# A change to a kernel

A Trainium2 kernel in raw Bass. Each change is traced through the code before it is run; then its result is given, and at the end why.

## The inputs

From the reference program:

~~~python
kernel_name = 'mk_metaformer_d1_conv_nchw512_r4_78ee2f'
~~~

The reference program's inputs, by name, type and shape:

~~~text
x: float32 [8, 128, 32, 32]
L0_conv_wq: float32 [128, 128]
L0_conv_bq: float32 [128]
L0_conv_wk: float32 [128, 128]
L0_conv_bk: float32 [128]
L0_conv_wv: float32 [128, 128]
L0_conv_bv: float32 [128]
L0_conv_wo: float32 [128, 128]
L0_conv_bo: float32 [128]
L0_ffn_wg: float32 [128, 16]
L0_ffn_w0: float32 [16, 128, 256]
L0_ffn_w1: float32 [16, 128, 256]
L0_ffn_wo: float32 [16, 256, 128]
~~~

## The kernel

This version passes the check below. Parts that the changes do not touch are left out, as marked.

~~~python
from contextlib import ExitStack
import concourse.bass as bass
from concourse import mybir
F32 = mybir.dt.float32
BF16 = mybir.dt.bfloat16
F16 = mybir.dt.float16
I32 = mybir.dt.int32
U32 = mybir.dt.uint32
ALU = mybir.AluOpType
ACT = mybir.ActivationFunctionType
AX = mybir.AxisListType
P = 128
WS = 8
TPC = 4
CHUNK = TPC * P
RING = 8
HALF = RING // 2
LAG = 4
class Ticks:
    def __init__(self):
        self.base, self.count = 0, 0
    def up(self, n=1):
        self.count += n
        return self.base + self.count
    def now(self):
        return self.base + self.count
def emit(nc, x, wq, bq, wk, bk, wv, bv, wo, bo, wg, w0, w1, w2, out):
    B, C, H, W = x.shape
    E, D, M = w0.shape
    assert C == P and D == P and M == 2 * P and H * W % CHUNK == 0
    GROUPS = 2
    NCH = B * H * W // CHUNK // GROUPS
    NT = NCH * TPC
    PAIRS = 2 * NT * P
    TILES = -(-(PAIRS // P + E - 1) // RING) * RING
    ROUNDS = TILES // RING
    MID = NT * P // 2
    assert MID <= 2048
    STEPS = NCH + LAG
    SPB = H * W // CHUNK
    SCALE = float(C) ** -0.5
    LN_C_EPS, LN_T_EPS = 1e-6, 1e-5
    tn_dram = [nc.dram_tensor(f"normed_{g}", (NT * P, D), F32, kind="Internal").ap() for g in range(GROUPS)]
    y_dram = [nc.dram_tensor(f"expert_rows_{g}", (TILES * P, D), F32, kind="Internal").ap() for g in range(GROUPS)]
    with ExitStack() as ctx:
        def sb(name, shape, dt=F32):
            return ctx.enter_context(nc.sbuf_tensor(name, shape, dt))
        def sem(name):
            return ctx.enter_context(nc.semaphore(name))
# ... lines 50 to 73 left out
        w2_sb = sb("w2_sb", [P, E, 2, D])
        x_sb = sb("x_sb", [P, GROUPS * NCH, CHUNK])
        t_sb = sb("t_sb", [P, GROUPS * NT, D])
        top_v = sb("top_v", [P, NT, 2])
        top_e = sb("top_e", [P, NT, 2])
        gate = sb("gate", [P, 2, GROUPS * NT])
        xw = sb("xw", [P, CHUNK])
        st = sb("st", [P, 2, TPC, 6])
        mv = sb("mv", [P, 2, TPC, 2])
# ... lines 83 to 88 left out
        xnT = sb("xnT", [P, CHUNK])
        q_sb = sb("q_sb", [P, CHUNK])
        k_sb = sb("k_sb", [P, CHUNK])
        vo_sb = sb("vo_sb", [P, TPC, P])
        smax = sb("smax", [P, TPC])
# ... lines 94 to 120 left out
        slot = sb("slot", [P, 2, NT])
        slot_i = sb("slot_i", [P, GROUPS, NT, 2], I32)
        hi_i = sb("hi_i", [P, NT, 2], I32)
        lo_i = sb("lo_i", [P, NT, 2], I32)
# ... lines 125 to 140 left out
        bank = [ctx.enter_context(nc.psum_tensor(f"bank{n}", [P, CHUNK], F32)) for n in range(8)]
        XT, XNT, Q, K, VO, S, PT, Y = bank
        OT, TNT = XT, PT
        LG = Y[:, 0:TPC * E]
        DN = S[:, 0:TPC]
        def by_tile(b):
            return b[:, :].rearrange("p (j n) -> p j n", j=TPC)
        w_in = sem("w_in"); e_in = sem("e_in"); x_in = [sem(f"x_in{n}") for n in range(GROUPS + 2)]
        pool_c = sem("pool_c"); vec = sem("vec")
        wt_ps = sem("wt_ps"); wt_sb = sem("wt_sb"); wvo_ps = sem("wvo_ps"); wvo_sb = sem("wvo_sb")
        xw_ok = sem("xw_ok")
        xt_ps = sem("xt_ps"); x_ok = sem("x_ok");
        stats = sem("stats"); xn_ok = sem("xn_ok")
        xnt_ps = sem("xnt_ps"); xnt_ok = sem("xnt_ok")
        q_ps = sem("q_ps"); k_ps = sem("k_ps"); vo_ps = sem("vo_ps"); qk_ok = sem("qk_ok"); vo_ok = sem("vo_ok")
        s_ps = sem("s_ps"); sc_ok = sem("sc_ok"); p_ok = sem("p_ok")
        pt_ps = sem("pt_ps"); pt_ok = sem("pt_ok")
        dn_ps = sem("dn_ps"); y_ps = sem("y_ps"); den_ok = sem("den_ok"); t_ok = sem("t_ok");
        tn_act = sem("tn_act"); tn_ok = sem("tn_ok"); tn_out = sem("tn_out");
        tnt_ps = sem("tnt_ps"); tnt_ok = sem("tnt_ok")
# ... lines 161 to 163 left out
        sel_ok = sem("sel_ok"); sel_used = sem("sel_used")
        gidx_ok = sem("gidx_ok"); xg_in = [sem(f"xg_in{u}") for u in range(RING)]
        xgt_ps = sem("xgt_ps"); xgt_ok = sem("xgt_ok")
        h_ps = sem("h_ps"); sil_ok = sem("sil_ok"); hid_ok = sem("hid_ok")
        ht_ps = sem("ht_ps"); ht_ok = sem("ht_ok"); ye_ps = sem("ye_ps"); ye_ok = sem("ye_ok")
        y_out = sem("y_out")
        cidx_ok = sem("cidx_ok"); yg_in = [sem(f"yg_in{j}") for j in range(TPC)]
        o_ok = sem("o_ok"); ot_ps = sem("ot_ps"); ot_half = sem("ot_half"); ot_ok = sem("ot_ok"); o_out = sem("o_out")
        NCONST = 14
        block = ctx.enter_context(nc.Block())
        def wait_apart(eng, *waits):
            waits = [(s, v if isinstance(v, int) else eng.to_reg(v)) for s, v in waits]
            eng.wait_ge(pool_c, NCONST)
            for s, v in waits:
                eng.wait_ge(s, v)
        def wait_past(eng, s, v):
            if not (isinstance(v, int) and v <= 0):
                eng.wait_ge(s, v)
        def by_window(a):
            return a.rearrange("c a (s h w k) -> c (a s) w h k", h=WS, w=W // WS, k=WS)
        def conv_steps(eng, g, step, ticks=None):
            def at(i, k):
                return k <= i < NCH + k
            lo = LAG if g > 0 or ticks is not None else LAG + 1
            for i in range(STEPS):
                if i < lo or i >= NCH - 1:
                    step(i, g * NCH + i, [at(i, k) for k in range(LAG + 1)], g > 0 and at(i, 1), g > 0 and at(i, 2))
                elif i == lo:
                    looped(eng, lo, NCH - 1, lambda i: step(i, g * NCH + i, [True] * (LAG + 1), g > 0, g > 0), ticks)
        def looped(eng, lo, hi, body, ticks=None):
            if ticks is None:
                with eng.Fori(lo, hi) as i:
                    body(i)
                return
            ticks.base, ticks.count = ticks.now(), 0
            start = ticks.base
            body(lo)
            per = ticks.count
            with eng.Fori(lo + 1, hi) as i:
                ticks.base, ticks.count = (i - lo) * per + start, 0
                body(i)
                assert ticks.count == per
            ticks.base, ticks.count = start + per * (hi - lo), 0
        @block.sync
        def _(sp):
            x_v = x.rearrange("b c (s h) w -> c b s (h w)", s=SPB)
            x_s = x_sb[:, :, :].rearrange("c (b s) t -> c b s t", s=SPB)
            out_v = out.rearrange("b c (s h) w -> c b s (h w)", s=SPB)
            sp.dma_start(x_s[:, 0, 0, :], x_v[:, 0, 0, :]).then_inc(x_in[0], 16)
            for n, w in enumerate((wq, wk, wo, wv)):
                sp.dma_start(raw[:, n, :], w).then_inc(w_in, 16)
            sp.dma_start(bo_row[:, :], bo.rearrange("(a c) -> a c", a=1)).then_inc(w_in, 16)
            for n, b in enumerate((bq, bk, bv)):
                sp.dma_start(bcols[:, n:n + 1], b.rearrange("(c a) -> c a", a=1)).then_inc(w_in, 16)
            sp.dma_start(x_s[:, 0, 1:SPB, :], x_v[:, 0, 1:SPB, :]).then_inc(x_in[1], 16)
            sp.dma_start(wg_sb[:, :], wg).then_inc(w_in, 16)
            half = B // GROUPS
            sp.dma_start(x_s[:, 1:half, :, :].rearrange("c b s t -> c b (s t)"),
                         x_v[:, 1:half, :, :].rearrange("c b s t -> c b (s t)")).then_inc(x_in[2], 16)
            for g in range(1, GROUPS):
                sp.dma_start(x_s[:, g * half:(g + 1) * half, :, :].rearrange("c b s t -> c b (s t)"),
                             x_v[:, g * half:(g + 1) * half, :, :].rearrange("c b s t -> c b (s t)")
                             ).then_inc(x_in[g + 2], 16)
            sp.dma_start(w01[:, :, 0, :], w0.rearrange("e d m -> d e m")).then_inc(e_in, 16)
            sp.dma_start(w01[:, :, 1, :], w1.rearrange("e d m -> d e m")).then_inc(e_in, 16)
            sp.dma_start(w2_sb[:, :, :, :], w2.rearrange("e (k m) d -> m e k d", k=2)).then_inc(e_in, 16)
            def tn_store(g, n):
                sp.wait_ge(tn_act, n + 1)
                sp.wait_ge(tn_ok, n + 1)
                rows = tn_dram[g].rearrange("(n j p) d -> p n j d", p=P, j=TPC)
                sp.dma_start(rows[:, bass.ds(n - g * NCH, 1), :, :], tn_sb[:, :, :].unsqueeze(1)).then_inc(tn_out, 16)
            def out_store(n):
                wait_apart(sp, (ot_ok, n + 1))
                dst = out.rearrange("b c (s h) w -> c b s (h w)", s=SPB)
                sp.dma_start(dst[:, bass.ds(n // SPB, 1), bass.ds(n % SPB, 1), :],
                             x_sb[:, bass.ds(n, 1), :].unsqueeze(1)).then_inc(o_out, 16)
            def step(g):
                def run(i, n, live, back, turn):
                    if turn:
                        out_store(n - NCH - 2)
                    if live[3]:
                        tn_store(g, n - 3)
                return run
            def y_store(g, r, half):
                n = (g * ROUNDS + r) * 2 + half
                sp.wait_ge(ye_ok, (n + 1) * HALF)
                rows = y_dram[g].rearrange("(r a u p) d -> p r a u d", p=P, a=2, u=HALF)
                sp.dma_start(rows[:, bass.ds(r, 1), half, :, :], ys[:, half:half + 1, :, :]).then_inc(y_out, 16)
                wait_apart(sp, (y_out, (n + 1) * 16))
            def y_round(g):
                def run(r):
                    y_store(g, r, 0)
                    y_store(g, r, 1)
                return run
            for g in range(GROUPS):
                conv_steps(sp, g, step(g))
                looped(sp, 0, ROUNDS, y_round(g))
            looped(sp, (GROUPS - 1) * NCH, GROUPS * NCH, out_store)
            sp.wait_ge(tn_out, GROUPS * NCH * 16)
            sp.wait_ge(y_out, GROUPS * ROUNDS * 32)
            sp.wait_ge(o_out, GROUPS * NCH * 16)
        @block.gpsimd
        def _(pool):
            made = Ticks()
            def make(ins):
                ins.then_inc(pool_c, 1)
                made.up()
            def count(dst, pattern, base_=0, per_partition=0):
                make(pool.iota(dst, pattern, base=base_, channel_multiplier=per_partition,
                               allow_small_or_imprecise_dtypes=True))
            make(pool.memset(ident[:, :], 0.0))
            make(pool.memset(ones_f[:, :], 1.0))
# ... lines 276 to 296 left out
            def gather_half(g, r, half, opening=False):
                n = g * ROUNDS + r
                us = range(half * HALF, (half + 1) * HALF)
                if not opening:
                    for u in us:
                        pool.wait_ge(xg_in[u], n * 16)
                pool.tensor_copy(gidx[:, half, :], src_i[:, bass.ds(r * RING + half * HALF, HALF)]).then_inc(gidx_ok, 1)
                for u in us:
                    free = [] if opening else [(xgt_ps, (n - 1) * RING + u + 1)]
                    wait_apart(pool, (gidx_ok, n * 2 + half + 1), *free)
                    pool.indirect_dma_start(
                        out=xg[:, u, :], out_offset=None, in_=tn_dram[g],
                        in_offset=bass.IndirectOffsetOnAxis(ap=gidx[:, half, u % HALF:u % HALF + 1], axis=0)
                    ).then_inc(xg_in[u], 16)
            def gather_round(g):
                def run(r, opening=False):
                    gather_half(g, r, 0, opening)
                    gather_half(g, r, 1, opening)
                return run
            def gather_back(g):
                def run(i, opening=False):
                    n = g * NCH + i
                    for half in range(2):
                        js = range(half * 2, half * 2 + 2)
                        if not opening:
                            for j in js:
                                pool.wait_ge(yg_in[j], n * 32)
                        pool.tensor_copy(cidx[:, half, :, :],
                                         slot_i[:, g, bass.ds(i * TPC + half * 2, 2), :]).then_inc(cidx_ok, 1)
                        free = [] if opening else [(o_ok, (n - 1) * 2 + half + 1)]
                        wait_apart(pool, (cidx_ok, n * 2 + half + 1), *free)
                        for j in js:
                            for k in range(2):
                                pool.indirect_dma_start(
                                    out=yg[:, j, k, :], out_offset=None, in_=y_dram[g],
                                    in_offset=bass.IndirectOffsetOnAxis(ap=cidx[:, half, j % 2, k:k + 1], axis=0)
                                ).then_inc(yg_in[j], 16)
                return run
            for g in range(GROUPS):
                pool.wait_ge(src_ok, g + 1)
                pool.wait_ge(tn_out, (g + 1) * NCH * 16)
                gather_round(g)(0, opening=(g == 0))
                looped(pool, 1, ROUNDS, gather_round(g))
                pool.wait_ge(y_out, (g + 1) * ROUNDS * 32)
                gather_back(g)(0, opening=(g == 0))
                looped(pool, 1, NCH, gather_back(g))
        @block.tensor
        def _(pe):
            def transposes(dst, srcs, ready):
                for j, s in enumerate(srcs):
                    mm = pe.transpose(dst[:, j * P:(j + 1) * P], s, ident[:, :])
                mm.then_inc(ready, 1)
            tiles = [slice(j * P, (j + 1) * P) for j in range(TPC)]
            pe.wait_ge(pool_c, NCONST)
            pe.wait_ge(w_in, 9 * 16)
            transposes(Q, [raw[:, n, :] for n in range(3)], wt_ps)
            pe.wait_ge(wt_sb, 2)
            pe.matmul(K[:, 0:P], raw[:, 3, :], woT[:, :], start=True, stop=True)
            pe.matmul(K[:, P:2 * P], bv_b[:, :], woT[:, :], start=True, stop=False)
            pe.matmul(K[:, P:2 * P], ones_row[:, :], bo_row[:, :], start=False, stop=True).then_inc(wvo_ps, 1)
            pe.wait_ge(wvo_sb, 4)
            def step(g):
                def run(i, n, live, back, turn):
                    if live[2]:
                        pe.wait_ge(qk_ok, 2 * (n - 1))
                        wait_past(pe, den_ok, n - 2)
                        for t in tiles:
                            mm = pe.matmul(S[:, t], q_sb[:, t], k_sb[:, t], start=True, stop=True)
                        mm.then_inc(s_ps, 1)
                    if live[0]:
                        wait_past(pe, xw_ok, 2 * n + 2)
                        wait_past(pe, x_ok, n)
                        if g > 0:
                            wait_past(pe, ot_ok, (g - 1) * NCH + i - 2)
                        transposes(XT, [xw[:, t] for t in tiles], xt_ps)
                    if live[1]:
                        pe.wait_ge(xn_ok, n)
                        wait_past(pe, xnt_ok, n - 1)
                        transposes(XNT, [xn[:, j, :] for j in range(TPC)], xnt_ps)
                        pe.wait_ge(xnt_ok, n)
                        wait_past(pe, qk_ok, 2 * (n - 1))
                        pe.matmul(Q[:, :], wqT[:, :], xnT[:, :], start=True, stop=True).then_inc(q_ps, 1)
                    if live[2]:
                        pe.wait_ge(p_ok, n - 1)
                        wait_past(pe, tnt_ok, n - 3)
                        transposes(PT, [prob[:, j, :] for j in range(TPC)], pt_ps)
                    if live[1]:
                        pe.matmul(K[:, :], wkT[:, :], xnT[:, :], start=True, stop=True).then_inc(k_ps, 1)
                    if live[2]:
                        pe.wait_ge(pt_ok, n - 1)
                        for j, t in enumerate(tiles):
                            mm = pe.matmul(DN[:, j:j + 1], pT[:, t], ones_f[:, 0:1], start=True, stop=True)
                        mm.then_inc(dn_ps, 1)
                        pe.wait_ge(vo_ok, n - 1)
                        wait_past(pe, lg_ok, n - 3)
                        for j, t in enumerate(tiles):
                            mm = pe.matmul(Y[:, t], pT[:, t], vo_sb[:, j, :], start=True, stop=True)
                        mm.then_inc(y_ps, 1)
                    if live[1]:
                        wait_past(pe, vo_ok, n - 1)
                        for t in tiles:
                            mm = pe.matmul(VO[:, t], xnT[:, t], wvo[:, :], start=True, stop=True)
                        mm.then_inc(vo_ps, 1)
                    if live[3]:
                        pe.wait_ge(tn_act, n - 2)
                        pe.wait_ge(tn_ok, n - 2)
                        pe.wait_ge(pt_ok, n - 1 if live[2] else (g + 1) * NCH)
                        transposes(TNT, [tn_sb[:, j, :] for j in range(TPC)], tnt_ps)
                    if turn:
                        pe.wait_ge(x_ok, n + 1 if live[0] else (g + 1) * NCH)
                        turn_back(n - NCH - 2)
                    if live[3]:
                        pe.wait_ge(tnt_ok, n - 2)
                        pe.wait_ge(t_ok, n - 1 if live[2] else (g + 1) * NCH)
                        wait_past(pe, lg_ok, n - 3)
                        for j, t in enumerate(tiles):
                            mm = pe.matmul(LG[:, j * E:(j + 1) * E], tnT[:, t], wg_sb[:, :], start=True, stop=True)
                        mm.then_inc(lg_ps, 1)
                return run
            def turn_back(n):
                pe.wait_ge(o_ok, 2 * (n + 1))
                transposes(OT, [o2[:, j, :] for j in range(TPC)], ot_ps)
            w01_v = w01[:, :, :, :].rearrange("p e a m -> p (e a m)")
            w2_v = w2_sb[:, :, :, :].rearrange("p e k d -> p (e k d)")
            expert_of = [pe.alloc_register(f"expert_of_tile{u}") for u in range(RING)]
            def load_experts(r, half):
                pe.load(expert_of[half * HALF:(half + 1) * HALF],
                        exp_01[0:1, bass.ds(r * RING + half * HALF, HALF)])
            def expert(u):
                return pe.snap(expert_of[u % RING], min_val=0, max_val=(E - 1) * 2 * M)
            def expert_round(g, r, start=False, end=False):
                n0 = (g * ROUNDS + r) * RING
                def turn_x(u):
                    n = n0 + u
                    pe.wait_ge(xg_in[u % RING], (g * ROUNDS + r + u // RING + 1) * 16)
                    wait_past(pe, xgt_ok, n - 1)
                    pe.transpose(bank[u % 2][:, 0:P], xg[:, u % RING, :], ident[:, :]).then_inc(xgt_ps, 1)
                def hidden(u, at):
                    n = n0 + u
                    pe.wait_ge(xgt_ok, n + 1)
                    wait_past(pe, hid_ok, n - 1)
                    pe.matmul(bank[2 + u % 2][:, :], xgT[:, u % 2, :], w01_v[:, bass.ds(at, 2 * M)],
                              start=True, stop=True).then_inc(h_ps, 1)
                def turn_h(u):
                    n = n0 + u
                    pe.wait_ge(hid_ok, n + 1)
                    wait_past(pe, ht_ok, n - 1)
                    pe.transpose(bank[4 + u % 2][:, 0:P], hid[:, u % 2, 0:P], ident[:, :])
                    pe.transpose(bank[4 + u % 2][:, P:M], hid[:, u % 2, P:M], ident[:, :]).then_inc(ht_ps, 1)
                def down(u, at):
                    n = n0 + u
                    pe.wait_ge(ht_ok, n + 1)
                    wait_past(pe, ye_ok, n - 1)
                    at = at // 2
                    pe.matmul(bank[6 + u % 2][:, 0:D], hT[:, u % 2, 0:P], w2_v[:, bass.ds(at, D)],
                              start=True, stop=False)
                    pe.matmul(bank[6 + u % 2][:, 0:D], hT[:, u % 2, P:M], w2_v[:, bass.ds(at + D, D)],
                              start=False, stop=True).then_inc(ye_ps, 1)
                if start:
                    load_experts(r, 0)
                    turn_x(0)
                for u in range(RING):
                    if not (end and u == RING - 1):
                        turn_x(u + 1)
                    hidden(u, expert(u))
                    if u == 2:
                        load_experts(r, 1)
                    if u == HALF + 2 and not end:
                        load_experts(r + 1, 0)
                    if not (start and u < 2):
                        down(u - 2, expert(u - 2))
                    if not (start and u < 1):
                        turn_h(u - 1)
                if end:
                    down(RING - 2, expert(RING - 2))
                    turn_h(RING - 1)
                    down(RING - 1, expert(RING - 1))
            for g in range(GROUPS):
                conv_steps(pe, g, step(g))
                pe.wait_ge(qk_ok, 2 * (g + 1) * NCH)
                pe.wait_ge(both_ok, g + 1)
                both_v = both[:, :, :].rearrange("p j e -> p (j e)")
                pe.matmul(K[:, :], ones_b[:, :], both_v, start=True, stop=True)
                pe.matmul(Q[:, :], before_b[:, :], both_v, start=True, stop=True).then_inc(rank_ps, 1)
                pe.wait_ge(cnt_ok, g + 1)
                def pick(i, b, first_=False, last=False):
                    pe.wait_ge(sel_ok, g * NT + i + 1)
                    for k in range(2):
                        mm = pe.matmul(K[:, 0:TILES], sel_p[:, b, k, :], sel_t[:, b, k, :],
                                       start=(first_ and k == 0), stop=(last and k == 1))
                    mm.then_inc(sel_used, 1)
                def picks(i2):
                    pick(i2 * 2, 0)
                    pick(i2 * 2 + 1, 1)
                pick(0, 0, first_=True)
                pick(1, 1)
                looped(pe, 1, NT // 2 - 1, picks)
                pick(NT - 2, 0)
                pick(NT - 1, 1, last=True)
                pe.wait_ge(src_ok, g + 1)
                if g == 0:
                    pe.wait_ge(e_in, 3 * 16)
                pe.wait_ge(exp_ok, g + 1)
                pe.wait_ge(ot_ok, g * NCH) if g > 0 else None
                expert_round(g, 0, start=True)
                looped(pe, 1, ROUNDS - 1, lambda r: expert_round(g, r))
                expert_round(g, ROUNDS - 1, end=True)
                pe.wait_ge(ye_ok, (g + 1) * TILES)
            def last_turn(n):
                pe.wait_ge(ot_ok, n)
                turn_back(n)
            looped(pe, (GROUPS - 1) * NCH, GROUPS * NCH, last_turn)
        @block.scalar
        def _(act):
            def out_copy(n):
                act.wait_ge(ot_ps, n + 1)
                dst = by_window(x_sb[:, bass.ds(n, 1), :])
                src = OT[:, :].rearrange("c (s w h k) -> c s w h k", s=CHUNK // W // WS, h=WS, k=WS)
                act.copy(dst[:, 0, :, :, :], src[:, 0, :, :, :]).then_inc(ot_half, 1)
                act.copy(dst[:, 1, :, :, :], src[:, 1, :, :, :]).then_inc(ot_ok, 1)
            def window_order(n):
                src = by_window(x_sb[:, bass.ds(n, 1), :])
                dst = xw[:, :].rearrange("c (s w h k) -> c s w h k", w=W // WS, h=WS, k=WS)
                for s in range(2):
                    act.copy(dst[:, s, :, :, :], src[:, s, :, :, :]).then_inc(xw_ok, 1)
            def step(g):
                def run(i, n, live, back, turn):
                    if live[0]:
                        act.wait_ge(xt_ps, n + 1)
                        act.copy(t_sb[:, bass.ds(n * TPC, TPC), :], by_tile(XT)).then_inc(x_ok, 1)
                        if not (isinstance(i, int) and i == NCH - 1 and g == GROUPS - 1):
                            window_order(n + 1)
                    if live[1]:
                        act.wait_ge(xnt_ps, n)
                        wait_past(act, vo_ps, n - 1)
                        act.copy(xnT[:, :], XNT[:, :]).then_inc(xnt_ok, 1)
                    if live[2]:
                        act.wait_ge(sc_ok, n - 1)
                        wait_past(act, pt_ps, n - 2)
                        h = P // 2
                        act.activation(prob[0:h, :, 0:h], sc[0:h, :, :], ACT.Exp, scale=SCALE)
                        act.activation(prob[h:P, :, h:P], sc[h:P, :, :], ACT.Exp, scale=SCALE).then_inc(p_ok, 1)
                    if live[1]:
                        act.wait_ge(q_ps, n)
                        wait_past(act, s_ps, n - 1)
                        act.activation(q_sb[:, :], Q[:, :], ACT.Identity, bias=bcols[:, 0:1]).then_inc(qk_ok, 1)
                    if live[2]:
                        act.wait_ge(pt_ps, n - 1)
                        wait_past(act, y_ps, n - 2)
                        act.copy(pT[:, :], PT[:, :]).then_inc(pt_ok, 1)
                    if live[1]:
                        act.wait_ge(k_ps, n)
                        act.activation(k_sb[:, :], K[:, :], ACT.Identity, bias=bcols[:, 1:2]).then_inc(qk_ok, 1)
                    if live[3]:
                        m = n - 3
                        used = [] if isinstance(m, int) and m == 0 else [(tnt_ps, m), (tn_out, m * 16)]
                        wait_apart(act, (stats, g * (STEPS - 1) + i + 1), *used)
                        normed(tn_sb, m, 1, range(TPC // 2)).then_inc(tn_act, 1)
                    if live[0]:
                        used = [] if isinstance(n, int) and n == 0 else [(xnt_ps, n)]
                        wait_apart(act, (stats, g * (STEPS - 1) + i + 1), *used)
                        normed(xn, n, 0, range(TPC)).then_inc(xn_ok, 1)
                    if live[3]:
                        act.wait_ge(tnt_ps, n - 2)
                        wait_past(act, lg_ps, n - 3)
                        act.copy(tnT[:, :], TNT[:, :]).then_inc(tnt_ok, 1)
                    if turn:
                        out_copy(n - NCH - 2)
                return run
            def normed(dst, n, k, js):
                for j in js:
                    rows = t_sb[:, bass.ds(n * TPC + j, 1), :].rearrange("p a d -> p (a d)")
                    ins = act.activation(dst[:, j, :], rows, ACT.Identity, bias=nb[:, k, j:j + 1],
                                         scale=rs[:, k, j:j + 1])
                return ins
            def x_copy(n0, u):
                n = n0 + u
                act.wait_ge(xgt_ps, n + 1)
                wait_past(act, h_ps, n - 1)
                act.copy(xgT[:, u % 2, :], bank[u % 2][:, 0:P]).then_inc(xgt_ok, 1)
            def silu(n0, u):
                n = n0 + u
                act.wait_ge(h_ps, n + 1)
                wait_past(act, hid_ok, n - 1)
                act.activation(sil[:, u % 2, :], bank[2 + u % 2][:, 0:M], ACT.Silu).then_inc(sil_ok, 1)
            def expert_round(g, r, start=False, end=False):
                n0 = (g * ROUNDS + r) * RING
                if start:
                    x_copy(n0, 0)
                for u in range(RING):
                    if not (end and u == RING - 1):
                        x_copy(n0, u + 1)
                    silu(n0, u)
            act.wait_ge(x_in[0], 16)
            window_order(0)
            for q in x_in[1:3]:
                act.wait_ge(q, 16)
            for g in range(GROUPS):
                if g + 1 < GROUPS:
                    act.wait_ge(x_in[g + 3], 16)
                conv_steps(act, g, step(g))
                act.wait_ge(dm_ok, g + 1)
                act.activation(ex[:, :], dm[:, :], ACT.Exp).then_inc(ex_ok, 1)
                act.wait_ge(rank_ps, g + 1)
                act.copy(cnt[:, :, :].rearrange("p e j -> p j e"),
                         K[:, :].rearrange("p (j e) -> p j e", e=E)).then_inc(cnt_ok, 1)
                expert_round(g, 0, start=True)
                looped(act, 1, ROUNDS - 1, lambda r: expert_round(g, r))
                expert_round(g, ROUNDS - 1, end=True)
            looped(act, (GROUPS - 1) * NCH, GROUPS * NCH, out_copy)
        @block.vector
        def _(dve):
            tick = Ticks()
            def then(ins):
                ins.then_inc(vec, 1)
                tick.up()
            def settled():
                dve.wait_ge(vec, tick.now())
            def chain(ins):
                then(ins)
                settled()
            dve.wait_ge(pool_c, NCONST)
            then(dve.memset(prob[:, :, :], 0.0))
            dve.wait_ge(w_in, 9 * 16)
            dve.tensor_copy(bv_b[:, :], bcols[:, 2:3].to_broadcast([P, P])).then_inc(wt_sb, 1)
            dve.wait_ge(wt_ps, 1)
            dve.tensor_copy(woT[:, :], Q[:, 2 * P:3 * P]).then_inc(wt_sb, 1)
            dve.tensor_copy(wqT[:, :], Q[:, 0:P]).then_inc(wvo_sb, 1)
            dve.tensor_copy(wkT[:, :], Q[:, P:2 * P]).then_inc(wvo_sb, 1)
# ... lines 626 to 630 left out
            def moments(rows, k):
                for j in range(TPC):
                    then(dve.bn_stats(st[:, k, j, :], rows[j]))
            def aggregate(ks):
                wait_apart(dve, (vec, tick.now()))
                for k in ks:
                    for j in range(TPC):
                        then(dve.bn_aggr(mv[:, k, j, :], st[:, k, j, :]))
            def largest(j):
                then(dve.max(best[:, j, :], LG[:, j * E:(j + 1) * E]))
            def places(j):
                ins = dve.max_index(best_i[:, j, :], best[:, j, :], LG[:, j * E:(j + 1) * E])
                if j < TPC - 1:
                    then(ins)
                else:
                    ins.then_inc(lg_ok, 1)
            def keep(i, dst, src):
                then(dve.tensor_copy(dst[:, bass.ds(i * TPC, TPC), :], src[:, :, 0:2]))
            def roots(k, ranked):
                done_ = 0
                def link(ins):
                    nonlocal done_
                    then(ins)
                    mine = tick.now()
                    if ranked is not None:
                        if done_ < TPC:
                            largest(done_)
# ... lines 658 to 673 left out
                dve.scalar_tensor_tensor(out=nb[:, k, :], in0=mv[:, k, :, 0], scalar=-1.0, in1=rs[:, k, :],
                                         op0=ALU.mult, op1=ALU.mult).then_inc(stats, 1)
            def token_rows(n, j):
                return t_sb[:, bass.ds(n * TPC + j, 1), :].rearrange("p a d -> p (a d)")
            def combine(n, half):
                js = (half * 2, half * 2 + 1)
                for j in js:
                    dve.wait_ge(yg_in[j], (n + 1) * 32)
                for j in js:
                    then(dve.scalar_tensor_tensor(out=o1[:, j, :], in0=yg[:, j, 0, :],
                                                  scalar=gate[:, 0, bass.ds(n * TPC + j, 1)],
                                                  in1=token_rows(n, j), op0=ALU.mult, op1=ALU.add))
                settled()
                wait_past(dve, ot_ps, n)
                for j in js:
                    ins = dve.scalar_tensor_tensor(out=o2[:, j, :], in0=yg[:, j, 1, :],
                                                   scalar=gate[:, 1, bass.ds(n * TPC + j, 1)],
                                                   in1=o1[:, j, :], op0=ALU.mult, op1=ALU.add)
                    if j == js[0]:
                        then(ins)
                ins.then_inc(o_ok, 1)
            def step(g):
                def run(i, n, live, back, turn):
                    if live[2]:
                        dve.wait_ge(s_ps, n - 1)
                        h = P // 2
                        sv = by_tile(S)
                        then(dve.tensor_reduce(smax[0:h, :], sv[0:h, :, 0:h], AX.X, ALU.max))
                        then(dve.tensor_reduce(smax[h:P, :], sv[h:P, :, h:P], AX.X, ALU.max))
                        reduced = tick.now()
                        dve.wait_ge(vo_ps, n - 1)
                        wait_past(dve, y_ps, n - 2)
                        dve.tensor_tensor(vo_sb[:, :, :], by_tile(VO), bvo[:, :].unsqueeze(1).to_broadcast([P, TPC, P]),
                                          ALU.add).then_inc(vo_ok, 1)
                        dve.wait_ge(vec, reduced)
# ... lines 709 to 714 left out
                    if live[0]:
                        wait_apart(dve, (x_ok, n + 1))
                        moments([token_rows(n, j) for j in range(TPC)], 0)
                    if live[0] or live[3]:
                        aggregate(([0] if live[0] else []) + ([1] if live[3] else []))
                        settled()
                        wait_past(dve, xn_ok, n if live[0] else (g + 1) * NCH)
                        if live[3]:
                            wait_past(dve, tn_act, n - 3)
                        if live[4]:
                            dve.wait_ge(lg_ps, n - 3)
                        roots(slice(0 if live[0] else 1, 2 if live[3] else 1), i - 4 if live[4] else None)
                    elif live[4]:
                        dve.wait_ge(lg_ps, n - 3)
# ... lines 729 to 738 left out
                    if live[2]:
                        dve.wait_ge(dn_ps, n - 1)
                        dve.reciprocal(den[:, :], DN).then_inc(den_ok, 1)
                    if live[3]:
                        m = n - 3
                        wait_past(dve, tnt_ps, m)
                        wait_past(dve, tn_out, m * 16)
                        for j in range(TPC // 2, TPC):
                            ins = dve.tensor_scalar(tn_sb[:, j, :], token_rows(m, j), mv[:, 1, j, 0:1],
                                                    rs[:, 1, j:j + 1], ALU.subtract, ALU.mult)
                            if j < TPC - 1:
# ... lines 750 to 753 left out
                    if live[2]:
                        m = n - 2
                        dve.wait_ge(y_ps, m + 1)
                        dve.wait_ge(den_ok, m + 1)
                        rows = [token_rows(m, j) for j in range(TPC)]
                        for j in range(TPC):
                            ins = dve.scalar_tensor_tensor(out=rows[j], in0=Y[:, tile_cols(j)],
# ... lines 761 to 767 left out
                    if back:
                        combine(n - NCH - 1, 1)
                return run
            def tile_cols(j):
                return slice(j * P, (j + 1) * P)
            def route(g):
                settled()
# ... lines 775 to 812 left out
                def pick_rows(i, b):
                    n = g * NT + i
                    wait_past(dve, sel_used, n - 1)
                    col = bass.ds(i, 1)
                    for k in range(2):
                        lo, hi = (v[:, col, k:k + 1].rearrange("p a b -> p (a b)") for v in (lo_f, hi_f))
                        then(dve.tensor_scalar(sel_p[:, b, k, :], iota_p[:, :], lo, None, ALU.is_equal))
                        ins = dve.tensor_scalar(sel_t[:, b, k, :], iota_t[:, :], hi, token_id[:, col],
                                                ALU.is_equal, ALU.mult)
                        if k == 0:
                            then(ins)
                    ins.then_inc(sel_ok, 1)
                def pick_two(i2):
                    pick_rows(i2 * 2, 0)
                    pick_rows(i2 * 2 + 1, 1)
# ... lines 828 to 835 left out
            def experts(g):
                def product(n0, u):
                    n = n0 + u
                    dve.wait_ge(sil_ok, n + 1)
                    wait_past(dve, ht_ps, n - 1)
                    dve.tensor_tensor(hid[:, u % 2, :], sil[:, u % 2, :], bank[2 + u % 2][:, M:2 * M],
                                      ALU.mult).then_inc(hid_ok, 1)
                def y_copy(n0, round_, u):
                    n = n0 + u
                    dve.wait_ge(ye_ps, n + 1)
                    half = (u // HALF) % 2
                    if u % HALF == 0:
                        wait_past(dve, y_out, ((round_ - 1) * 2 + half + 1) * 16)
                    dve.tensor_copy(ys[:, half, u % HALF, :], bank[6 + u % 2][:, 0:D]).then_inc(ye_ok, 1)
                def ht_copy(n0, u):
                    n = n0 + u
                    dve.wait_ge(ht_ps, n + 1)
                    wait_past(dve, ye_ps, n - 1)
                    dve.tensor_copy(hT[:, u % 2, :], bank[4 + u % 2][:, 0:M]).then_inc(ht_ok, 1)
                def one_round(r, start=False):
                    n0 = (g * ROUNDS + r) * RING
                    for u in range(RING):
                        product(n0, u)
                        if not (start and u < 2):
                            y_copy(n0, g * ROUNDS + r, u - 2)
                        if not (start and u < 1):
                            ht_copy(n0, u - 1)
                one_round(0, start=True)
                looped(dve, 1, ROUNDS, one_round)
                n0 = (g + 1) * TILES
                y_copy(n0, None, -2)
                ht_copy(n0, -1)
                y_copy(n0, None, -1)
            for g in range(GROUPS):
                conv_steps(dve, g, step(g), tick)
                if g == 0:
# ... lines 872 to 874 left out
            def last_rows(n):
                combine(n, 0)
                combine(n, 1)
            looped(dve, (GROUPS - 1) * NCH, GROUPS * NCH, last_rows, tick)
_INS = ["x", "L0_conv_wq", "L0_conv_bq", "L0_conv_wk", "L0_conv_bk", "L0_conv_wv", "L0_conv_bv",
        "L0_conv_wo", "L0_conv_bo", "L0_ffn_wg", "L0_ffn_w0", "L0_ffn_w1", "L0_ffn_wo"]
def kernel(**inputs):
# ... lines 882 to 887 left out
    for name in _INS:
        a = _np.ascontiguousarray(inputs[name])
        arrays[f"in_{name}"] = a
        args.append(nc.dram_tensor(f"in_{name}", a.shape, _mybir.dt.from_np(a.dtype), kind="ExternalInput").ap())
    shape = inputs["x"].shape
    out = nc.dram_tensor("out_0", shape, _mybir.dt.from_np(_np.dtype("float32")), kind="ExternalOutput").ap()
    emit(nc, *args, out)
    r = _run(nc, [arrays], core_ids=[0])
    return r.results[0]["out_0"]
~~~

## The check

Each version is built for the chip and then run in the instruction-level simulator with its race detector on. The run must end, and the outputs must be finite and agree with the reference within bounds. A version can fail by a data race, a semaphore race, a deadlock, NaN or inf, wrong values, a read of memory that it has not written, or a refusal by the build. The simulator fills memory that was never written with NaN and refuses most reads of bytes that still belong to an earlier tile.

## Change 1, to the kernel above

~~~diff
--- before.py
+++ after.py
@@ -190,6 +190,8 @@
                     step(i, g * NCH + i, [at(i, k) for k in range(LAG + 1)], g > 0 and at(i, 1), g > 0 and at(i, 2))
                 elif i == lo:
                     looped(eng, lo, NCH - 1, lambda i: step(i, g * NCH + i, [True] * (LAG + 1), g > 0, g > 0), ticks)
+        def ahead(i, live):
+            return live[0] and not (isinstance(i, int) and i == NCH - 1)
         def looped(eng, lo, hi, body, ticks=None):
             if ticks is None:
                 with eng.Fori(lo, hi) as i:
@@ -357,18 +359,6 @@
             pe.wait_ge(wvo_sb, 4)
             def step(g):
                 def run(i, n, live, back, turn):
-                    if live[2]:
-                        pe.wait_ge(qk_ok, 2 * (n - 1))
-                        wait_past(pe, den_ok, n - 2)
-                        for t in tiles:
-                            mm = pe.matmul(S[:, t], q_sb[:, t], k_sb[:, t], start=True, stop=True)
-                        mm.then_inc(s_ps, 1)
-                    if live[0]:
-                        wait_past(pe, xw_ok, 2 * n + 2)
-                        wait_past(pe, x_ok, n)
-                        if g > 0:
-                            wait_past(pe, ot_ok, (g - 1) * NCH + i - 2)
-                        transposes(XT, [xw[:, t] for t in tiles], xt_ps)
                     if live[1]:
                         pe.wait_ge(xn_ok, n)
                         wait_past(pe, xnt_ok, n - 1)
@@ -397,14 +387,22 @@
                         for t in tiles:
                             mm = pe.matmul(VO[:, t], xnT[:, t], wvo[:, :], start=True, stop=True)
                         mm.then_inc(vo_ps, 1)
+                    if live[1]:
+                        pe.wait_ge(qk_ok, 2 * n)
+                        wait_past(pe, den_ok, n - 1)
+                        for t in tiles:
+                            mm = pe.matmul(S[:, t], q_sb[:, t], k_sb[:, t], start=True, stop=True)
+                        mm.then_inc(s_ps, 1)
+                    if ahead(i, live):
+                        pe.wait_ge(x_ok, n + 1)
+                        if g > 0:
+                            wait_past(pe, ot_ok, (g - 1) * NCH + i - 2)
+                        token_rows(n + 1)
                     if live[3]:
                         pe.wait_ge(tn_act, n - 2)
                         pe.wait_ge(tn_ok, n - 2)
                         pe.wait_ge(pt_ok, n - 1 if live[2] else (g + 1) * NCH)
                         transposes(TNT, [tn_sb[:, j, :] for j in range(TPC)], tnt_ps)
-                    if turn:
-                        pe.wait_ge(x_ok, n + 1 if live[0] else (g + 1) * NCH)
-                        turn_back(n - NCH - 2)
                     if live[3]:
                         pe.wait_ge(tnt_ok, n - 2)
                         pe.wait_ge(t_ok, n - 1 if live[2] else (g + 1) * NCH)
@@ -412,7 +410,13 @@
                         for j, t in enumerate(tiles):
                             mm = pe.matmul(LG[:, j * E:(j + 1) * E], tnT[:, t], wg_sb[:, :], start=True, stop=True)
                         mm.then_inc(lg_ps, 1)
+                    if turn:
+                        pe.wait_ge(x_ok, n + 2 if ahead(i, live) else (g + 1) * NCH)
+                        turn_back(n - NCH - 2)
                 return run
+            def token_rows(n):
+                pe.wait_ge(xw_ok, 2 * (n + 1))
+                transposes(XT, [xw[:, t] for t in tiles], xt_ps)
             def turn_back(n):
                 pe.wait_ge(o_ok, 2 * (n + 1))
                 transposes(OT, [o2[:, j, :] for j in range(TPC)], ot_ps)
@@ -472,6 +476,7 @@
                     turn_h(RING - 1)
                     down(RING - 1, expert(RING - 1))
             for g in range(GROUPS):
+                token_rows(g * NCH)
                 conv_steps(pe, g, step(g))
                 pe.wait_ge(qk_ok, 2 * (g + 1) * NCH)
                 pe.wait_ge(both_ok, g + 1)
@@ -519,13 +524,11 @@
                 dst = xw[:, :].rearrange("c (s w h k) -> c s w h k", w=W // WS, h=WS, k=WS)
                 for s in range(2):
                     act.copy(dst[:, s, :, :, :], src[:, s, :, :, :]).then_inc(xw_ok, 1)
+            def x_rows(n):
+                act.wait_ge(xt_ps, n + 1)
+                act.copy(t_sb[:, bass.ds(n * TPC, TPC), :], by_tile(XT)).then_inc(x_ok, 1)
             def step(g):
                 def run(i, n, live, back, turn):
-                    if live[0]:
-                        act.wait_ge(xt_ps, n + 1)
-                        act.copy(t_sb[:, bass.ds(n * TPC, TPC), :], by_tile(XT)).then_inc(x_ok, 1)
-                        if not (isinstance(i, int) and i == NCH - 1 and g == GROUPS - 1):
-                            window_order(n + 1)
                     if live[1]:
                         act.wait_ge(xnt_ps, n)
                         wait_past(act, vo_ps, n - 1)
@@ -547,6 +550,9 @@
                     if live[1]:
                         act.wait_ge(k_ps, n)
                         act.activation(k_sb[:, :], K[:, :], ACT.Identity, bias=bcols[:, 1:2]).then_inc(qk_ok, 1)
+                    if ahead(i, live):
+                        act.wait_ge(xt_ps, n + 1)
+                        window_order(n + 1)
                     if live[3]:
                         m = n - 3
                         used = [] if isinstance(m, int) and m == 0 else [(tnt_ps, m), (tn_out, m * 16)]
@@ -560,6 +566,8 @@
                         act.wait_ge(tnt_ps, n - 2)
                         wait_past(act, lg_ps, n - 3)
                         act.copy(tnT[:, :], TNT[:, :]).then_inc(tnt_ok, 1)
+                    if ahead(i, live):
+                        x_rows(n + 1)
                     if turn:
                         out_copy(n - NCH - 2)
                 return run
@@ -589,11 +597,14 @@
                     silu(n0, u)
             act.wait_ge(x_in[0], 16)
             window_order(0)
+            x_rows(0)
             for q in x_in[1:3]:
                 act.wait_ge(q, 16)
             for g in range(GROUPS):
-                if g + 1 < GROUPS:
-                    act.wait_ge(x_in[g + 3], 16)
+                if g > 0:
+                    act.wait_ge(x_in[g + 2], 16)
+                    window_order(g * NCH)
+                    x_rows(g * NCH)
                 conv_steps(act, g, step(g))
                 act.wait_ge(dm_ok, g + 1)
                 act.activation(ex[:, :], dm[:, :], ACT.Exp).then_inc(ex_ok, 1)
~~~

### Trace

1. Hunks in order.
- `ahead(i, live)` is added: true when `live[0]` and i is not the int NCH-1.
- PE step head: the S matmul (`qk_ok`, `den_ok`, `s_ps`) and the XT transpose (`xw_ok`, `x_ok`, `ot_ok`, `xt_ps`) are removed.
- PE after VO: S now comes under `live[1]` with waits `qk_ok` 2n and `den_ok` n-1. Under `ahead`, XT for n+1 follows.
- PE: `turn_back(n - NCH - 2)` moves from before the LG matmul to after it, with its `x_ok` wait now n+2.
- PE: helper `token_rows(n)`, plus a prologue call `token_rows(g * NCH)` per group.
- ACT: the x copy becomes `x_rows`. `window_order(n+1)` comes after the k copy, and `x_rows(n+1)` after the tnT copy. Per-group prologues use xw, `t_sb` and `x_in`.

2. The xw/XT handshake from the start. ACT runs `window_order(0)`, so `xw_ok`=2. PE `token_rows(0)` waits for 2 and makes `xt_ps`=1. ACT `x_rows(0)` makes `x_ok`=1. At i=0, PE waits `x_ok` 1, then `xw_ok` 4. ACT waits `xt_ps` 1 and rewrites xw (4), PE transposes (`xt_ps`=2), and ACT copies (`x_ok`=2). A middle trip n has `x_ok` n+1, `xw_ok` 2n+4, `xt_ps` n+2, `x_ok` n+2. At i=NCH-1 `ahead` is false, which leaves all three at NCH chunks. The loop stops before NCH-1, so a symbolic i never meets the last chunk. Closed by `act.wait_ge(xt_ps, n + 1)` for xw and `pe.wait_ge(x_ok, n + 1)` for XT.

3. Group 1 prologue. ACT waits `x_in[3]`, writes xw for chunk NCH (`xw_ok` 2NCH+2) and waits `xt_ps` NCH+1. PE calls `token_rows(NCH)` after `ye_ok` reached TILES. That count depends on every expert copy of bank 0, including the last `xgt_ok`, so bank 0 has no reader left. For group 0, the chunks after the first are read only after `for q in x_in[1:3]`. x[0] is covered by `x_in[0]`.

4. S and its alias `DN = S[:, 0:TPC]`. In step i PE writes DN for chunk n-2 after `p_ok` n-1, which follows the DVE read of S. The new S write for chunk n-1 waits `den_ok` n-1, and the reciprocal of step i gives exactly n-1. At g=1, i=1 the wait is for NCH, the total of group 0. At g=0, i=1 the value is 0 and is skipped. At i=NCH the reciprocal is still live. `qk_ok` 2n is met by the q and k copies of the same ACT step. q_sb is next overwritten after `s_ps` n-1 in the next step. Counts hold.

5. Does the `den_ok` n-1 wait make a cycle in the printed DVE code? Before the reciprocal DVE needs `s_ps` n-1, `vo_ps` n-1, `y_ps` n-2, `x_ok` n+1, `xn_ok` n, `tn_act` n-3 and `lg_ps` n-3. Each is produced in step i-1. No cycle from these.

6. XT against OT, which are the same bank. `token_rows(n+1)` in step i waits `ot_ok` i-2 for g=1. `turn_back` of step i-1 handled chunk i-3, whose `out_copy` gives i-2. The other direction is covered by `x_ok` n+2, produced by `x_rows(n+1)` before `out_copy` in ACT order. That `x_rows` needs only PE's XT and the tnT copy, both earlier on PE than `turn_back`. Bank 0 is ordered.

7. What waits for `turn_back`? In step i of group 1 it turns chunk m = n-NCH-2 and raises `ot_ps` to n-NCH-1. DVE `combine(n - NCH - 1, half)` of the same step has `wait_past(dve, ot_ps, n)` with argument n-NCH-1, so both halves of combine in step i wait for this very `turn_back`. The printed half 1 stands at the end of the DVE step, after the chunk's Y rows. It is harmless there.

8. Half 0 must run too, since `turn_back` waits `o_ok` 2(m+1) and each half adds one. Its call lies in omitted lines of `run`, so its place is bounded here by what the passing version allows. At i=3 the old PE waited `tn_ok` n-2 for TNT before `turn_back`. DVE raises that count in the same step in its tn_sb loop. A half 0 ahead of that loop would hold `tn_ok` behind `ot_ps`, and the old kernel would have hung. Half 0 is therefore after the tn_sb loop: in the short gap before `dve.wait_ge(y_ps, m + 1)`, or in the gap after the Y instruction, adjacent to half 1.

9. The gap before Y is four lines. After `if j < TPC - 1:` it can hold the chained `then`, the `tn_ok` increment and a two-line `if back` call, in the style of `combine` and `pick_rows`. The gap after Y must end the instruction, raise `t_ok` and, it seems, call `moments` for k=1. Splitting combine in two also makes little sense if both halves are adjacent. The text is unseen, so the place before Y is probable and not proved.

10. With that place, take g=1, i=3, n=NCH+3. DVE `combine(2, 0)` waits `ot_ps` 2, which comes from `turn_back(1)` in PE step 3. The new PE order is TNT, then LG with `pe.wait_ge(t_ok, n - 1 if live[2] ...)`, that is NCH+2, then `turn_back(1)`. `t_ok` NCH+2 comes from the DVE Y rows of chunk n-2 in step 3, behind `combine(2, 0)`. DVE waits for PE's `turn_back`, and PE waits for DVE's Y rows. Both queues stop. The old order put `turn_back` before the `t_ok` wait, which broke this cycle.

11. Trip i=2 gets through: `combine(1, ·)` waits `ot_ps` 1, and PE has no `live[3]` work, so `turn_back(0)` is reached once `o_ok` is 2. The `den_ok` wait there is met before half 0. The first stop would be i=3.

12. Remaining: ACT `x_rows(n+1)` writes `t_sb` rows disjoint from those DVE reads. SP `out_store` waits on `ot_ok`, which grows in the same order. No new operand form appears, and no unwritten bytes are read.

13. Weighing. The handshakes on xw, XT, S and DN hold. The move of `turn_back` behind LG's `t_ok` wait closes a cycle with the first half of `combine` if that half precedes the Y rows, as the old ordering and the gap sizes suggest. Such a cycle would occur on every schedule. The forecast is a deadlock in group 1 at i=3; the remaining doubt is the unseen place of half 0.

Verdict before the run: it deadlocks (chance of passing: 23 in 100).

### Result

The version deadlocked.

~~~text
DeadlockException: Deadlock detected!
simulate(): machine quiescent with 9 timeline(s) still parked — deadlock:
  Core 0: PE waits for DVE, DVE waits for PE.
  The program has branches, so an instruction said to be still to come may never run.
  Core 0: PE is stuck at I-2324 (EventSemaphore, just before kernel.py:411): t_ok (Sem132) is 9 and must be >= 10. DVE I-5970 (TensorScalarPtr, kernel.py:771) would add 1, but comes 6 instructions after I-5963, where DVE is stuck; 5 more instructions would add to it.
  Core 0: DVE is stuck at I-5963 (TensorScalarPtr, kernel.py:700): ot_ps (Sem174) is 1 and must be >= 2. PE I-2334 (Matmult, kernel.py:349) would add 1, but comes 9 instructions after I-2324, where PE is stuck; 5 more instructions would add to it.
  Core 0: ACT is stuck at I-4146 (TensorCopy, kernel.py:520): ot_ps (Sem174) is 1 and must be >= 2. PE I-2334 (Matmult, kernel.py:349) would add 1, but comes 9 instructions after I-2324, where PE is stuck; 5 more instructions would add to it.
  Core 0: PL is stuck at I-520 (RegisterMove, just before kernel.py:332): o_ok (Sem173) is 4 and must be >= 5. DVE I-5964 (TensorScalarPtr, kernel.py:700) would add 1, but comes 1 instruction after I-5963, where DVE is stuck; 13 more instructions would add to it.
  Core 0: SP is stuck at I-146 (DMACopy, kernel.py:240): ot_ok (Sem176) is 1 and must be >= 2. 
~~~

## Trying a fix

Step 10 names this cycle: PE needs `t_ok` 10, which is NCH+2 with NCH = 8, while DVE's `combine` needs `ot_ps` 2 from the `turn_back` moved behind LG. `turn_back` must precede LG's `t_ok` wait again, keeping the new `x_ok` value.

~~~diff
--- before.py
+++ after.py
@@ -404,4 +404,7 @@
                         pe.wait_ge(pt_ok, n - 1 if live[2] else (g + 1) * NCH)
                         transposes(TNT, [tn_sb[:, j, :] for j in range(TPC)], tnt_ps)
+                    if turn:
+                        pe.wait_ge(x_ok, n + 2 if ahead(i, live) else (g + 1) * NCH)
+                        turn_back(n - NCH - 2)
                     if live[3]:
                         pe.wait_ge(tnt_ok, n - 2)
@@ -411,7 +414,4 @@
                             mm = pe.matmul(LG[:, j * E:(j + 1) * E], tnT[:, t], wg_sb[:, :], start=True, stop=True)
                         mm.then_inc(lg_ps, 1)
-                    if turn:
-                        pe.wait_ge(x_ok, n + 2 if ahead(i, live) else (g + 1) * NCH)
-                        turn_back(n - NCH - 2)
                 return run
             def token_rows(n):
~~~

`ot_ps` then rises before PE waits for `t_ok`, so DVE can finish the combine and the Y rows. The `x_ok` n+2 wait needs ACT's tnT copy and `x_rows`, fed by TNT and XT, both earlier on PE, so it adds no cycle. Without `ahead`, TNT's `tn_act` wait still orders OT behind the last `out_copy`. The loop trips and the tail of group 1 remain unrun, a modest risk. Chance of passing: 88 in 100.

The patched version passed the check.

The run confirms that issuing `turn_back` before LG's `t_ok` wait removes the deadlock and that no second fault shows in the check; the patched version was not run on a chip. It cures the fault and gives up only placing `turn_back` behind LG. "`turn_back` must precede" holds for this repair: running `combine` half 0 after the Y rows would break the same cycle, but its call is left out. The forecast's list for `x_ok` n+2 omits ACT's `stats` waits, whose count DVE raises before that combine.

## Why change 1 failed

The deciding rule comes from the code and the message: each queue blocks at its wait, and each missing increment lies behind the other queue's wait. Before the change, PE's program order protected these lines, because the `turn_back` that DVE needed was issued ahead of PE's wait for DVE's Y rows. A chip would hang too (not run); the Trainium skill's hang page lists unsatisfiable semaphore waits as a cause.

The trace in hindsight. Step 10 decided the case, and the patched version bears it out.

Step 5 is incomplete: the counts it lists are produced in step i-1, but the list leaves out `dve.wait_ge(dn_ps, n - 1)`, which stands before the reciprocal and is produced in step i. PE issues DN before the new S, so no cycle arises there.

Step 6 is false in "needs only PE's XT and the tnT copy, both earlier on PE". The tnT copy is an ACT instruction, and ACT also passes `stats` and other waits before `x_rows`. Its conclusion about the order in bank 0 stands.

Steps 8 and 9 bounded half 0 through left-out lines, and step 9 called the gap before Y only probable. The message settles it: I-5963 and I-5964 precede I-5970.

To carry over. When a PE block is moved past a semaphore wait, check whether the increment which that wait needs comes only after a wait, on its own engine or through another, for the moved block's own increment. When the block is moved back, check that the reuse waits of any bank that two names share still fit the order in which the two are written.
